# A change to a kernel

A Trainium2 kernel in raw Bass. Each change is traced through the code before it is run; then its result is given, and at the end why.

## The inputs

From the reference program:

~~~python
kernel_name = 'mk_xattn_ffn_d2_seqx_r4_6a32d1'
~~~

The reference program's inputs, by name, type and shape:

~~~text
x: float32 [2, 1024, 256]
ctx_1024: float32 [2, 154, 256]
fside_BxSxS2_0: float32 [2, 1024, 154]
mask_BxSxS2_ik0: int32 [2, 1024, 154]
L0_xattn_wq: float32 [256, 256]
L0_xattn_bq: float32 [256]
L0_xattn_wk: float32 [256, 256]
L0_xattn_bk: float32 [256]
L0_xattn_wv: float32 [256, 256]
L0_xattn_bv: float32 [256]
L0_xattn_wo: float32 [256, 256]
L0_xattn_bo: float32 [256]
L0_ffn_gate_w: float32 [8, 256]
L0_ffn_wg: float32 [8, 1024, 256]
L0_ffn_wu: float32 [8, 1024, 256]
L0_ffn_wd: float32 [8, 256, 1024]
L1_xattn_Wq: float32 [256, 256]
L1_xattn_bq: float32 [256]
L1_xattn_Wk: float32 [256, 256]
L1_xattn_bk: float32 [256]
L1_xattn_Wv: float32 [256, 256]
L1_xattn_bv: float32 [256]
L1_xattn_beta_risk: float32 []
L1_xattn_beta_prio: float32 []
L1_xattn_beta_impl: float32 []
L1_ffn_Wg: float32 [8, 256]
L1_ffn_W1: float32 [8, 256, 1024]
L1_ffn_W2: float32 [8, 512, 256]
~~~

## The kernel

This version passes the check below. Parts that the changes do not touch are left out, as marked.

~~~python
from contextlib import ExitStack
import concourse.bass as bass
from concourse import mybir
ALU = mybir.AluOpType
ACT = mybir.ActivationFunctionType
AX = mybir.AxisListType.X
F32, F16, BF16 = mybir.dt.float32, mybir.dt.float16, mybir.dt.bfloat16
I32, U32 = mybir.dt.int32, mybir.dt.uint32
P = 128
D = 256
KC = D // P
H = 16
DK = D // H
B = 2
E = 8
TOP = 2
N = 2048
NT = N // P
GT = 4
NG = NT // GT
GW = GT * P
# ... lines 22 to 27 left out
BLK = 256
REGION = N + BLK
MAXBLK = N * TOP // BLK + E
AHEAD = MAXBLK + 2
# ... lines 32 to 34 left out
CH = 1024
STAGES = 3
# ... lines 37 to 40 left out
RW = 2 * D + 8
TOKEN, SECOND, GAIN, FIRST = range(D, D + 4)
# ... lines 43 to 48 left out
    def settle(self):
        self.eng.wait_ge(self.sem, self.n)
def two_layers(nc, a, out):
    with ExitStack() as ctx:
        def sb(name, shape, dt=F32):
            return ctx.enter_context(nc.sbuf_tensor(name, shape, dt))
        sems = {}
        def S(name):
            if name not in sems:
                sems[name] = ctx.enter_context(nc.semaphore(name))
            return sems[name]
        ps = ctx.enter_context(nc.psum_tensor("ps", [P, 8, 512], F32))
        psh = ps[:, :, :].bitcast(F16)
        psb = ps[:, :, :].bitcast(BF16)
        rows = nc.dram_tensor("rows", (E * REGION, RW // 2), F32, kind="Internal").ap()
        q_out = nc.dram_tensor("q_out", (NG, 2, D, GW), F16, kind="Internal").ap()
        k_out = nc.dram_tensor("k_out", (B, 2, D, SK), F16, kind="Internal").ap()
        attended = nc.dram_tensor("attended", (N, D), F32, kind="Internal").ap()
        WS = 6144
        probs = sb("probs", [P, 2 * 20 * GW], F16)
        keys = sb("keys", [P, B * 2 * H * SK], F16)
        expo = sb("expo", [P, 2 * 4 * GW], F16)
        queries = sb("queries", [P, 2 * KC * GW], F16)
        qs1 = sb("qs1", [P, 8 * GW], F16)
        inbox = sb("inbox", [P, 2 * 2 * 1664], F16)
        heads = sb("heads", [P, 2 * 2048], F16)
        def part(arena, at, shape, dt=F32, rows=P):
            size = 1
            for n in shape[1:]:
                size *= n
            width = size * (1 if dt in (F16, BF16) else 2)
            v = arena[0:rows, at:at + width]
            if dt != F16:
                v = v.bitcast(dt)
            if len(shape) > 2:
                names = "abcdef"[:len(shape) - 1]
                v = v.rearrange("p (" + " ".join(names) + ") -> p " + " ".join(names), **dict(zip(names[1:], shape[2:])))
            return v, at + width
        ident = sb("ident", [P, P])
        identb = sb("identb", [P, P], BF16)
        identh = sb("identh", [P, P], F16)
        earlier = sb("earlier", [P, P], BF16)
        onesb = sb("onesb", [P, P], BF16)
        mean = sb("mean", [P, P])
        iota_i = sb("iota_i", [P, AHEAD], I32)
        iota = sb("iota", [P, AHEAD])
        iota8 = iota[:, 0:8]
        head_of = sb("head_of", [P, 8], F16)
        quad_of = sb("quad_of", [P, 4], F16)
# ... lines 98 to 100 left out
        zeros = sb("zeros", [P, RW])
# ... lines 102 to 104 left out
        slot0 = sb("slot0", [P, 2, WS], F16)
        early = slot0[:, 0, :]
        ctxT, at = part(early, 0, [P, B, KC, SK])
        ctxR, at = part(early, at, [P, B, KC, 4, QW])
        w_sb = {n: sb("w_" + n, [P, KC, D]) for n in ("wq", "wo", "Wq")}
        for n in ("wk", "wv"):
            w_sb[n], at = part(early, at, [P, KC, D])
        k_parts = [part(early, at, [P, KC, 2, SK], F16)[0], part(heads, 0, [P, KC, 2, SK], F16)[0]]
# ... lines 113 to 118 left out
        qs0, at = part(slot0[:, 1, :], 0, [P, 8 * GW], F16)
        v_tmp, at = part(slot0[:, 1, :], at, [P, D])
# ... lines 121 to 127 left out
        mask_raw, at = part(inbox, 0, [P, GT, SK], I32)
        maskT_raw, at = part(inbox, at, [P, GW], I32)
        maskR_raw, at = part(inbox, at, [QW, GW], I32, rows=QW)
        penalties = sb("penalties", [P, NT * SK], F16)
        pen, _ = part(penalties, 0, [P, NT, SK], BF16)
        turned_masks = sb("turned_masks", [P, NG * GW], F16)
        penT, _ = part(turned_masks, 0, [P, NG, GW], BF16)
        edge = sb("edge", [P, NG, GW], BF16)
        k_blk, k_at = part(keys, 0, [P, B, H, SK], F16)
        k_main, k_at = part(keys, k_at, [P, B, H, KM], F16)
        k_rest = sb("k_rest", [P, B, 4, 2 * P], F16)
        v_ext = sb("v_ext", [P, B, H, VW], F16)
        v_rem = sb("v_rem", [P, B, 4, 4, VW], F16)
        ctx1, at = part(heads, 0, [P, B, KC, SK])
        folded, at = part(heads, at, [P, B, KC, SE])
        bq_rep, at = part(heads, at, [P, KC, P])
        shift, at = part(turned_masks, 0, [P, B, SK])
        bv_rep, _ = part(turned_masks, at, [P, KC, P])
        v_sum, _ = part(turned_masks, at, [P, B, DE])
        gate_v = sb("gate_v", [P, KC, E])
# ... lines 148 to 159 stand in the diff
        for n in ("Wk", "Wv"):
            w_sb[n], at = part(qs1, at, [P, KC, D])
        q_hi, at = part(queries, 0, [P, KC, GW], F16)
        q_lo, at = part(queries, at, [P, KC, GW], F16)
        mx = sb("mx", [P, GT, H])
        nm = sb("nm", [P, GT, 2 * H], BF16)
        e_ring, _ = part(expo, 0, [P, 4, GW])
        p_hi, at = part(probs, 0, [P, 20, GW], F16)
        p_lo, _ = part(probs, at, [P, 20, GW], F16)
        o_lo, at = part(heads, 0, [P, 2, 8, DK])
        o_sum, at = part(heads, at, [P, 2, 8, DK])
        o_n, at = part(heads, at, [P, GT, D])
        rden = sb("rden", [P, 2, 8])
        oT, at = part(heads, at, [P, 2, D])
        att, at = part(expo, 0, [P, 2, GT, SK])
        k1T, _ = part(expo, at, [P, B, KC, SK])
        pT, at = part(queries, 0, [P, 2, GW], F16)
        pTr, at = part(queries, at, [QW, 2, GW], F16, rows=QW)
        mx1 = sb("mx1", [P, 2, GT])
        den1 = sb("den1", [P, 2, GT])
        rd1 = sb("rd1", [P, GT])
        passed, at = part(queries, 0, [1, AHEAD, E], rows=1)
        skipped, at = part(queries, at, [1, E], rows=1)
        row_of, at = part(queries, at, [1, AHEAD], rows=1)
        in_use, at = part(queries, at, [1, AHEAD], rows=1)
# ... lines 185 to 190 stand in the diff
        ix8 = sb("ix8", [P, GT, 8], U32)
        dv = sb("dv", [P, GT])
        ev = sb("ev", [P, GT])
        dn = sb("dn", [P, GT])
        sel = sb("sel", [P, GT, E])
# ... lines 196 to 208 left out
        row_to = sb("row_to", [P, 2], I32)
        slot_s = sb("slot_s", [P, NT, TOP], I32)
# ... lines 211 to 215 left out
        table = [sb("table0", [1, 96], I32), sb("table1", [1, 96], I32)]
        stage, _ = part(inbox, 0, [P, STAGES, CH])
        slot1, at = part(probs, 0, [P, 2, WS], F16)
        w_hl = [slot0, slot1]
        h_hi, at = part(probs, at, [P, 8, BLK], F16)
        h_lo, at = part(probs, at, [P, 8, BLK], F16)
        s_act, at = part(probs, at, [P, 2, 2 * BLK])
        x_raw, at = part(probs, at, [P, 2, RW], F16)
        w_sb["WvT"], _ = part(probs, 2 * WS, [P, KC, D])
        v_hl, at = part(probs, 2 * WS, [P, B, 2, DE], F16)
        v_rest, at = part(probs, at, [QW, B, 2, DE], F16, rows=QW)
        xTs = (xT, xTr)
        h32, keys_at = part(keys, keys_at, [P, 2, 2 * BLK])
        xbT, keys_at = part(keys, keys_at, [P, 2, KC, BLK], F16)
# ... lines 230 to 232 left out
        L = [Layer(), Layer()]
        for n, l in enumerate(L):
            l.n, l.r = n, f"r{n}"
            l.I = (1024, 512)[n]
            l.lg = lambda g: ps[:, 6 if g == NG - 1 else 0, 0:GT * E]
            l.pos = lambda g, n=n: ps[:, 6, DE:DE + GT * E] if n else ps[:, 3 if g < 2 else 1, 0:GT * E]
            l.hc = l.I // P
            l.pairs = l.hc // 2
# ... lines 241 to 246 stand in the diff
            l.gate_col = lambda kc, c, n=n: (kc * 1024 + c * P)
            l.up_col = lambda kc, c, n=n: ((2048, 512)[n] + kc * 1024 + c * P)
            l.down_at = (4096, 2048)[n]
            l.beside = (([0], [1], [2], [3], [4, 5]), ([0], [1, 2], []))[n]
        def weighed(t, a, b):
# ... lines 252 to 256 left out
        L[0].chunks = [(a[w], 1024 * i, 2048 * n + 1024 * i) for n, w in enumerate(("wg", "wu", "wd")) for i in range(2)]
        L[1].chunks = [(a["W1"], 0, 0), (a["W1"], 1024, 1024), (a["W2"], 0, 2048)]
# ... lines 259 to 263 left out
        def _(sp):
# ... lines 265 to 269 left out
            sp.dma_start(x[:, 0:GT, :], a["x"][0:GW, :].rearrange("(t p) d -> p t d", p=P)).then_inc(S("ld_x0"), 16)
            sp.dma_start(w_sb["wq"][:, :, :], a["wq"].rearrange("(k p) n -> p k n", p=P)).then_inc(S("ld_wq"), 16)
            def load_masks(g):
                b, q0 = g // 2, (g % 2) * GW
                sp.dma_start(mask_raw[:, :, :], a["mask"][g * GW:(g + 1) * GW, :].rearrange("(t p) s -> p t s", p=P)).then_inc(S("ld_mask"), 16)
                sp.dma_start(maskT_raw[:, :], a["maskT"][b, 0:KM, q0:q0 + GW]).then_inc(S("ld_mask"), 16)
                sp.dma_start(maskR_raw[0:KR, :], a["maskT"][b, KM:SK, q0:q0 + GW]).then_inc(S("ld_mask"), 16)
            load_masks(0)
            sp.dma_start(x[:, GT:2 * GT, :], a["x"][GW:2 * GW, :].rearrange("(t p) d -> p t d", p=P)).then_inc(S("ld_x1"), 16)
# ... lines 279 to 313 left out
            for g in (2, 3):
                sp.dma_start(x[:, g * GT:(g + 1) * GT, :],
                             a["x"][g * GW:(g + 1) * GW, :].rearrange("(t p) d -> p t d", p=P)).then_inc(S(f"ld_x{g}"), 16)
# ... lines 317 to 330 left out
            def keep_rows(l, g, signal):
                sp.dma_start(l.sums[g * GW:(g + 1) * GW, :].rearrange("(t p) d -> p t d", p=P), x[:, g * GT:(g + 1) * GT, :]).then_inc(S(signal), 16)
# ... lines 333 to 335 left out
            def fetch(l, e, n):
                src, col, _ = l.chunks[n]
                k = len(l.chunks)
                if isinstance(e, int):
                    if e * k + n >= STAGES:
                        sp.wait_ge(S(f"w_ready{l.n}"), e * k + n - STAGES + 1)
                    w = src[e]
                else:
                    sp.wait_ge(S(f"w_ready{l.n}"), e * k + n - STAGES + 1)
                    w = src[bass.ds(e, 1), :, :].rearrange("e p n -> (e p) n")
                sp.dma_start(stage[:, n % STAGES, :], w[:, col:col + CH]).then_inc(S(f"staged_{n}"), 16)
            def clear_padding(l):
                def clear(e, signal):
                    row = sp.value_load(table[l.n][0:1, bass.ds(e + TB_PAD, 1)], min_val=0, max_val=E * REGION - BLK)
                    sp.dma_start(rows[bass.ds(row, BLK), :].rearrange("(p s) d -> p (s d)", p=P),
# ... lines 351 to 359 stand in the diff
            sp.wait_ge(S("mask_used"), 3 * NG)
            stack_queries(3)
            k0 = len(L[0].chunks)
            for n in range(STAGES):
                fetch(L[0], 0, n)
# ... lines 365 to 367 left out
            for n in range(STAGES, k0):
                fetch(L[0], 0, n)
# ... lines 370 to 380 left out
            for n in range(STAGES):
                fetch(L[0], 1, n)
            sp.dma_start(w_sb["Wv"][:, :, :], a["Wv"].rearrange("(k p) n -> p k n", p=P)).then_inc(S("ld_v1"), 16)
            sp.dma_start(brow["Bv"][:, :], a["Bv"].unsqueeze(0).broadcast_to([P, D])).then_inc(S("ld_v1"), 16)
            for n in range(STAGES, k0):
                fetch(L[0], 1, n)
            with sp.Fori(2, E) as e:
                for n in range(k0):
                    fetch(L[0], e, n)
            sp.wait_ge(S("w_ready0"), E * k0)
            for n in range(len(L[1].chunks)):
                fetch(L[1], 0, n)
            added(L[0])
# ... lines 394 to 399 stand in the diff
            clear_padding(L[1])
            with sp.Fori(L[1].early, E) as e:
                for n in range(len(L[1].chunks)):
                    fetch(L[1], e, n)
# ... lines 404 to 406 left out
        def _(pool):
# ... lines 408 to 411 left out
            ch(pool.affine_select(out=ident[:, :], in_=ident[:, :], compare_op=ALU.not_equal, fill=1.0, base=0,
                                  pattern=[[-1, P]], channel_multiplier=1))
            ch(pool.affine_select(out=earlier[:, :], in_=identb[:, :], compare_op=ALU.is_gt, fill=0.0, base=0,
                                  pattern=[[1, P]], channel_multiplier=-1))
# ... lines 416 to 419 left out
            ch(pool.iota(iota_i[:, :], pattern=[[1, AHEAD]], base=0, channel_multiplier=0))
            ch.settle()
            ch(pool.tensor_copy(iota[:, :], iota_i[:, :]))
# ... lines 423 to 434 left out
            def spread_bias():
                pool.wait_ge(S("ld_bo"), 16)
                rest = bo_f
                for n in range(3):
                    ch(pool.tensor_copy(bo_p[n][:, :], rest[:, :]))
                    ch.settle()
                    if n < 2:
                        ch(pool.tensor_tensor(bo_r[:, :], rest[:, :], bo_p[n][:, :], ALU.subtract))
# ... lines 443 to 450 left out
            for g in range(NG):
# ... lines 452 to 454 left out
                if g == 1:
                    ch(pool.memset(zeros[:, :], 0.0))
                    ch.settle()
                    pool.memset(zeros[:, :].rearrange("p (s d) -> p s d", s=2)[:, :, TOKEN].bitcast(I32), FAR).then_inc(S("zeros_set"), 1)
# ... lines 459 to 463 left out
            def low_parts(l, e, slot, chunks):
                k = len(l.chunks)
                for n in chunks:
                    at = l.chunks[n][2]
                    pool.wait_ge(S(f"w_hi{l.n}"), e * k + n + 1)
                    w = l.w(slot)
                    pool.tensor_tensor(w[:, 1, at:at + CH], stage[:, n % STAGES, :], w[:, 0, at:at + CH],
                                       ALU.subtract).then_inc(S(f"w_ready{l.n}"), 1)
            def add_results(l, e):
# ... lines 473 to 475 left out
                with pool.Fori(first, end) as g:
                    wait_counted(pool, S(r + "_carried"), g + 1)
                    pool.tensor_copy(row_to[:, :], carried[:, bass.ds(g, 1), :, 1].bitcast(I32).rearrange("p b h -> p (b h)")).then_inc(S(r + "_to"), 1)
                    wait_counted(pool, S(r + "_to"), g + 1)
                    wait_counted(pool, S(r + "_y"), g + 2)
                    for hf in range(2):
                        pool.indirect_dma_start(
                            out=l.sums, out_offset=bass.IndirectOffsetOnAxis(ap=row_to[:, hf:hf + 1], axis=0),
                            in_=yb[:, hf, :], in_offset=None, bounds_check=N - 1, oob_is_err=False,
# ... lines 485 to 487 left out
            def scale_phi():
# ... lines 489 to 491 left out
                ch(pool.tensor_tensor(betas[:, 3:4], betas[:, 3:4], betas[:, 2:3], ALU.subtract))
# ... lines 493 to 508 left out
            def scatter(l, g):
                r = l.r
                pool.wait_ge(S(r + "_xp"), g + 1)
                pool.wait_ge(S(r + "_slot"), g + 1)
                for t in range(GT):
# ... lines 514 to 528 stand in the diff
                    ch.settle()
                    ins = pool.tensor_tensor(to[:, t, D:2 * D], xln[:, t, :], to[:, t, 0:D], ALU.subtract)
                    if t < GT - 1:
                        ch(ins)
                ins.then_inc(S(r + "_xp"), 1)
            spread_bias()
            for g in range(NG):
                split_rows(L[0], g)
                scatter(L[0], g)
                if g == 1:
                    pool.wait_ge(S("a0_st"), 20 * (NG - 1))
# ... lines 540 to 547 stand in the diff
        def _(pe):
            def mm(o, l, r, start, stop, **kw):
                return pe.matmul(o, l, r, start=start, stop=stop, **kw)
            def project_keys(wn, ctxT, bank):
                for b in range(B):
# ... lines 553 to 700 left out
            turn("a0", 0, xln, done=2)
            project_q("a0", 0, w_sb["wq"])
            for n in range(12):
                score_max(0, n)
                if n == 2:
                    pe.wait_ge(S("k_split"), B)
                    turn("a0", 1, xln, 4, done=3)
# ... lines 708 to 711 left out
            for g in range(NG):
                more = g + 1 < NG
                for u in range(20):
# ... lines 715 to 724 left out
                    if g + 2 < NG and u == 13:
                        pe.wait_ge(S("a0_mx"), 12 * (g + 1) + 11)
                        turn("a0", g + 2, xln, done=g + 4)
# ... lines 728 to 761 left out
            def experts(l):
# ... lines 763 to 799 left out
                with pe.Fori(0, E // l.slots) as pr:
                    for slot in range(l.slots):
                        packed = pe.value_load(tb[0:1, bass.ds(pr * l.slots + slot + TB_PACKED, 1)], min_val=0, max_val=PACK * 2 * PACK)
                        first, end, half = packed // (2 * PACK), packed // 2 % PACK, packed % 2
                        wait_counted(pe, S(f"w_ready{l.n}"), (pr * l.slots + slot + 1) * len(l.chunks))
                        wh, wl = l.w(slot)[:, 0, :], l.w(slot)[:, 1, :]
# ... lines 806 to 843 left out
            def turn_tokens(g):
# ... lines 845 to 851 left out
                pe.wait_ge(S(f"ld_x{g}"), 32)
# ... lines 853 to 864 left out
            def turn_weights(g):
                pe.wait_ge(S("a1_p"), GT * (g + 1))
                if g:
                    pe.wait_ge(S("a1_plo"), g)
                for t in range(GT):
                    pe.transpose(ps[:, 4, t * P:(t + 1) * P], att[:, g % 2, t, 0:KM], ident[:, :])
                for t in range(GT):
                    last = pe.transpose(ps[0:KR, 5, t * P:(t + 1) * P], att[:, g % 2, t, KM:SK], ident[:, :])
                last.then_inc(S("a1_pT_ps"), 1)
            def weigh_tokens(g):
                pe.wait_ge(S("a1_plo"), g + 1)
                pe.wait_ge(S("t1_out"), min(g + 3, NG))
                if g:
                    pe.wait_ge(S("a1_x"), GT * g)
                    pe.wait_ge(S("r1_lg"), g)
                if g >= 2:
                    pe.wait_ge(S("r1_slot"), g - 1)
                b = g // 2
                for t in range(GT):
                    o, tk = weighed(t, 0, DE), slice(t * P, (t + 1) * P)
                    mm(o, pT[:, 0, tk], v_hl[:, b, 0, :], True, False)
                    mm(o, pT[:, 0, tk], v_hl[:, b, 1, :], False, False)
                    mm(o, pT[:, 1, tk], v_hl[:, b, 0, :], False, False)
                    mm(o, pTr[0:KR, 0, tk], v_rest[0:KR, b, 0, :], False, False)
                    mm(o, pTr[0:KR, 0, tk], v_rest[0:KR, b, 1, :], False, False)
                    last = mm(o, pTr[0:KR, 1, tk], v_rest[0:KR, b, 0, :], False, True)
                last.then_inc(S("a1_o_ps"), 1)
            project_weighed_values()
            turn_tokens(0)
            score_tokens(0)
            turn_tokens(1)
            score_tokens(1)
# ... lines 897 to 911 stand in the diff
            route_positions(L[1], 3)
            route_counts(L[1])
            experts(L[1])
        @block.scalar
        def _(act):
            def x_evac(c, g, dst, bank=0):
                act.wait_ge(S(c + "_xT_ps"), g + 1)
                act.copy(dst[:, :, :], ps[:, bank:bank + 2, :]).then_inc(S(c + "_xT"), 1)
# ... lines 920 to 928 left out
            def high_part(l, e, slot, n):
                at = l.chunks[n][2]
                act.wait_ge(S(f"staged_{n}"), (e + 1 + l.n * E) * 16)
                act.copy(l.w(slot)[:, 0, at:at + CH], stage[:, n % STAGES, :]).then_inc(S(f"w_hi{l.n}"), 1)
            def normalise(c, g, done, tiles=range(GT)):
                act.wait_ge(S(c + "_nb"), done)
                for t in tiles:
                    n = g * GT + t
                    ins = act.activation(xln[:, t, :], x[:, n, :], ACT.Identity, bias=nb[c][:, n:n + 1], scale=ry[c][:, n:n + 1])
# ... lines 938 to 943 left out
            def rows_turned(g, tiles, bank, turned):
                cols = slice(tiles.start * P, tiles.stop * P)
                act.wait_ge(S("r0_xT_ps"), turned)
                act.copy(xT[:, :, cols], ps[:, bank:bank + 2, cols]).then_inc(S("r0_xT"), 1)
            def out_turned(g, j):
# ... lines 949 to 951 left out
                act.copy(oT[:, :, :], ps[:, out_bank(g), :]).then_inc(S("a0_oT"), 1)
            def low_outputs(g, t):
# ... lines 954 to 960 left out
                act.copy(o_lo[:, :, :, :], ps[:, at:at + 2, 0:8 * VW].rearrange("p b (h v) -> p b h v", v=VW)[:, :, :, DK + 1:VW]).then_inc(S("a0_olo"), 1)
            def maxima_turned(g):
                act.wait_ge(S("a0_mT_ps"), g + 1)
                act.copy(edge[QW:QW + 2 * H, g, :], psb[QW:QW + 2 * H, 2, 0:GW]).then_inc(S("a0_mT"), 1)
# ... lines 965 to 973 left out
            for g in range(NG):
                more = g + 1 < NG
                for u in range(21):
# ... lines 977 to 981 left out
                    if u:
                        act.wait_ge(S("a0_exp"), 20 * g + u)
                        act.copy(p_hi[:, u - 1, :], e_ring[:, (u - 1) % 4, :]).then_inc(S("a0_phi"), 1)
# ... lines 985 to 999 left out
                    if g == NG - 2 and u in (4, 7, 9):
                        high_part(L[0], 0, 0, (4, 7, 9).index(u))
# ... lines 1002 to 1019 left out
            for n in range(STAGES, len(L[0].chunks)):
                high_part(L[0], 0, 0, n)
# ... lines 1022 to 1035 left out
            def experts(l):
# ... lines 1037 to 1041 left out
                def load(g):
                    row = act.value_load(tb[0:1, bass.ds(g + TB_ROW, 1)], min_val=0, max_val=E * REGION - BLK)
                    act.dma_start(x_raw[:, :, :].bitcast(F32), rows[bass.ds(row, BLK), :].rearrange("(h p) d -> p h d", p=P)).then_inc(S(r + "_xraw"), 16)
                def one_block(g, coming=None):
                    def split(step):
                        if coming:
                            for n in l.beside[step]:
                                high_part(l, *coming, n)
                    for j in range(pairs + 1):
# ... lines 1051 to 1055 left out
                        if j:
                            act.wait_ge(S(r + "_h32"), n + 2)
                            act.copy(h_hi[:, 2 * j - 2:2 * j, :].rearrange("p c t -> p (c t)"), h32[:, (j - 1) % 2, :]).then_inc(S(r + "_hh"), 1)
# ... lines 1059 to 1088 left out
                with act.Fori(0, E // l.slots - 1) as pr:
                    for slot in range(l.slots):
                        blocks_of(pr * l.slots + slot, (pr * l.slots + slot + l.early, (slot + l.early) % l.slots))
                for e in range(E - l.slots, E):
                    blocks_of(e, (e + l.early, (e + l.early) % l.slots) if e + l.early < E else None)
# ... lines 1094 to 1096 left out
            for n in range(len(L[1].chunks)):
                high_part(L[1], 0, 0, n)
            def tokens_turned(g):
# ... lines 1100 to 1102 left out
                act.copy(xTs[g % 2][:, :, :], ps[:, 0:2, :]).then_inc(S("t1_out"), 1)
# ... lines 1104 to 1108 left out
            def weights_turned(g):
                act.wait_ge(S("a1_pT_ps"), g + 1)
                if g:
                    act.wait_ge(S("a1_o_ps"), g)
                act.copy(pT[:, 0, :], ps[:, 4, :]).then_inc(S("a1_pT"), 1)
                act.copy(pTr[0:KR, 0, :], ps[0:KR, 5, :]).then_inc(S("a1_pT"), 1)
            def tokens_normalised(g):
# ... lines 1116 to 1121 stand in the diff
            weights_turned(0)
            tokens_turned(2)
            exponentials(1)
            weights_turned(1)
            tokens_turned(3)
            tokens_normalised(0)
# ... lines 1128 to 1133 stand in the diff
            weights_turned(3)
            tokens_normalised(2)
# ... lines 1136 to 1143 stand in the diff
            ch = Chain(dve, S("dve_step"))
            def moments(c, t0, n):
                for t in range(n):
                    ch(dve.bn_stats(stats[:, t, :], x[:, t0 + t, :]))
                ch.settle()
# ... lines 1149 to 1154 stand in the diff
                ch.settle()
                ch(dve.tensor_scalar(y.bitcast(I32), v.bitcast(I32), -0.5, 1597463007.0, ALU.mult, ALU.add))
                ch.settle()
                for step in range(3):
                    ch(dve.tensor_tensor(r, y, y, ALU.mult))
                    ch.settle()
                    ch(dve.scalar_tensor_tensor(r, r, -0.5, v, ALU.mult, ALU.mult))
                    ch.settle()
                    last = dve.scalar_tensor_tensor(y, r, 1.5, y, ALU.add, ALU.mult)
                    if step < 2:
                        ch(last)
                        ch.settle()
                return last
            def scale_and_shift(c, t0, n):
                ch(inverse_root(c, t0, n))
                ch.settle()
                dve.scalar_tensor_tensor(nb[c][:, t0:t0 + n], mv[c][:, t0:t0 + n, 0], -1.0, ry[c][:, t0:t0 + n],
                                         ALU.mult, ALU.mult).then_inc(S(c + "_nb"), 1)
# ... lines 1173 to 1192 left out
            moments("a0", 0, GT)
            scale_and_shift("a0", 0, GT)
            dve.wait_ge(S("a0_nb"), 1)
            for t in range(2):
                ins = dve.tensor_scalar(xln[:, t, :], x[:, t, :], mv["a0"][:, t, 0:1], ry["a0"][:, t:t + 1], ALU.subtract, ALU.mult)
# ... lines 1198 to 1200 left out
            def key_parts(b):
                for oc in range(KC):
# ... lines 1203 to 1205 left out
                    ins = dve.scalar_tensor_tensor(kt[:, oc, 1, :], kp, bk, kt[:, oc, 0, :], ALU.add, ALU.subtract)
# ... lines 1207 to 1217 left out
            def value_parts(b, rem):
# ... lines 1219 to 1230 left out
                ins = dve.tensor_tensor(to[:, :, DK + 1:VW], vh, to[:, :, 0:DK], ALU.subtract)
# ... lines 1232 to 1245 left out
            dve.wait_ge(S("ld_x1"), 16)
            moments("a0", GT, GT)
            scale_and_shift("a0", GT, GT)
# ... lines 1249 to 1267 left out
            def weighed_value_parts():
                dve.wait_ge(S("ld_v1"), 2 * 16)
                dve.wait_ge(S("kv_ps"), 5)
                for rem, to, n in ((0, v_hl, P), (1, v_rest, KR)):
# ... lines 1272 to 1278 left out
                    ins = dve.tensor_tensor(to[0:n, :, 1, :], v_sum[0:n, :, :], to[0:n, :, 0, :], ALU.subtract)
# ... lines 1280 to 1283 left out
            def q_low(g):
                for oc in range(KC):
# ... lines 1286 to 1288 left out
                    dve.scalar_tensor_tensor(q_lo[:, oc, :], ps[:, q_bank(g) + oc, :], bcol["bq"][:, oc:oc + 1], q_hi[:, oc, :],
                                             ALU.add, ALU.subtract).then_inc(S("a0_qlo"), 1)
# ... lines 1291 to 1311 left out
            def negate(g):
# ... lines 1313 to 1317 left out
                dve.scalar_tensor_tensor(nm[:, :, H:2 * H], mx[:, :, :], -1.0, nm[:, :, 0:H], ALU.mult, ALU.subtract).then_inc(S("a0_nm"), 1)
# ... lines 1319 to 1327 left out
            def choose(l, g):
                r = l.r
                tg = slice(g * GT, (g + 1) * GT)
                if l.n == 0:
                    take_logits(l, g)
                dve.wait_ge(S(r + "_lg"), g + 1)
                for t in range(GT):
                    ch(dve.max(mx8[:, t, :], lg[:, t, :]))
                ch.settle()
                for t in range(GT):
                    ch(dve.max_index(ix8[:, t, :], mx8[:, t, :], lg[:, t, :]))
                ch(dve.tensor_tensor(dv[:, :], mx8[:, :, 1], mx8[:, :, 0], ALU.subtract))
                ch.settle()
                if l.n == 0:
                    difference(l, g)
                ch(dve.tensor_copy(idxf[:, tg, :], ix8[:, :, 0:TOP]))
                ch.settle()
                ch(dve.tensor_tensor(oh[:, tg, :, :], iota8[:, :].unsqueeze(1).unsqueeze(1).broadcast_to([P, GT, TOP, E]),
                                     idxf[:, tg, :].unsqueeze(3).broadcast_to([P, GT, TOP, E]), ALU.is_equal))
                ch.settle()
                ch(dve.tensor_tensor(sel[:, :, :], oh[:, tg, 0, :], oh[:, tg, 1, :], ALU.add))
                ch.settle()
                ch(dve.tensor_copy(selb[:, :, :], sel[:, :, :]))
                ch(dve.tensor_reduce(gsum[:, :], sel[:, :, :].rearrange("p t e -> p e t"), AX, ALU.add))
                ch.settle()
                dve.tensor_tensor(cumb[:, g + 1, :], cumb[:, g, :], gsum[:, :], ALU.add).then_inc(S(r + "_sel"), 1)
            def place(l, g):
                r = l.r
                tg = slice(g * GT, (g + 1) * GT)
                dve.wait_ge(S(r + "_pos_ps"), g + 1)
                pos = l.pos(g).rearrange("p (t e) -> p t e", e=E)
                ch(dve.tensor_tensor(ohp[:, tg, :, :], oh[:, tg, :, :], pos.unsqueeze(2).broadcast_to([P, GT, TOP, E]), ALU.mult))
                ch.settle()
                ch(dve.tensor_reduce(posk[:, :, :], ohp[:, tg, :, :], AX, ALU.add))
# ... lines 1362 to 1370 stand in the diff
                if l.n:
                    ch(dve.tensor_scalar(drop[:, :, :], posk[:, :, :], float(l.cap), None, ALU.is_ge))
                ch(dve.scalar_tensor_tensor(to, idxf[:, tg, :], float(REGION), posk[:, :, :], ALU.mult, ALU.add))
                ch.settle()
                ch(dve.tensor_tensor(beside[:, :, SECOND], dn[:, :], ev[:, :], ALU.mult))
                if l.n:
                    ch(dve.scalar_tensor_tensor(slot_s[:, tg, :], drop[:, :, :], float(FAR), slotf[:, tg, :], ALU.mult, ALU.add))
                ch.settle()
                dve.tensor_tensor(beside[:, :, GAIN], dn[:, :], beside[:, :, SECOND], ALU.subtract).then_inc(S(r + "_slot"), 1)
            def count(l):
# ... lines 1381 to 1396 left out
                ch(dve.tensor_tensor(blk_passed[:, :, :], iota[:, :].unsqueeze(2).broadcast_to([P, AHEAD, E]),
# ... lines 1398 to 1400 left out
                ch(dve.tensor_tensor(passed[:, :, :], iota[0:1, :].unsqueeze(2).broadcast_to([1, AHEAD, E]),
                                     be.unsqueeze(1).broadcast_to([1, AHEAD, E]), ALU.is_ge))
                ch(dve.tensor_scalar(skipped[:, :], nblk[0:1, :], float(-BLK), float(REGION), ALU.mult, ALU.add))
                ch(dve.tensor_tensor(first_block[:, :], be, nblk[0:1, :], ALU.subtract))
                ch(dve.scalar_tensor_tensor(room[:, :], nblk[0:1, :], float(BLK), cnt[0:1, :], ALU.mult, ALU.subtract))
                ch(dve.tensor_scalar(in_use[:, :], iota[0:1, :], blk_end[0:1, 7:8], None, ALU.is_lt))
                ch(dve.scalar_tensor_tensor(tb[0:1, TB_PAD:TB_PAD + E], iota8[0:1, :], float(REGION), cnt[0:1, :], ALU.mult, ALU.add))
# ... lines 1408 to 1414 left out
                ch(dve.scalar_tensor_tensor(row_of[:, :], iota[0:1, :], float(BLK), row_of[:, :], ALU.mult, ALU.add))
# ... lines 1416 to 1424 left out
            for g in range(NG):
                more = g + 1 < NG
                for u in range(20):
                    dve.wait_ge(S("a0_phi"), 20 * g + u + 1)
                    dve.tensor_tensor(p_lo[:, u, :], e_ring[:, u % 4, :], p_hi[:, u, :], ALU.subtract).then_inc(S("a0_plo"), 1)
# ... lines 1430 to 1433 left out
                    if g == 0 and u in (1, 2):
                        dve.wait_ge(S(f"ld_x{u + 1}"), 16)
                        moments("a0", (u + 1) * GT, GT)
                    if g == 0 and u == 3:
                        scale_and_shift("a0", 2 * GT, 2 * GT)
                    if g == 0 and u in (14, 16):
                        key_blocks(1, (u - 14) // 2)
                    if g == 0 and u == 19:
                        dve.wait_ge(S("kv_ps"), 3)
                        dve.tensor_tensor(gate[:, :, :, :], gate[:, :, :, :],
                                          ps[:, 6, 0:2 * E].rearrange("p (n e) -> p n e", n=2).unsqueeze(2).broadcast_to([P, 2, KC, E]),
                                          ALU.subtract).then_inc(S("kv_done"), 1)
# ... lines 1446 to 1449 left out
                    if g and u == 12:
                        dve.wait_ge(S("a0_x"), 2 * g)
                        moments("r0", (g - 1) * GT, GT)
                    if g and u == 14:
                        scale_and_shift("r0", (g - 1) * GT, GT)
# ... lines 1455 to 1457 left out
                if g:
                    choose(L[0], g - 1)
                head_outputs(g, 1)
                head_outputs(g, 2)
                if g:
                    place(L[0], g - 1)
# ... lines 1464 to 1467 left out
            moments("r0", (NG - 1) * GT, 2)
            update(NG - 1, 1)
            dve.wait_ge(S("a0_x"), 2 * NG)
            moments("r0", (NG - 1) * GT + 2, 2)
            scale_and_shift("r0", (NG - 1) * GT, GT)
            choose(L[0], NG - 1)
            place(L[0], NG - 1)
            repeat_columns()
            count(L[0])
            def experts(l):
# ... lines 1478 to 1481 left out
                def turned(g):
# ... lines 1483 to 1486 left out
                    dve.scalar_tensor_tensor(share[:, :], raw[:, :, FIRST], expert_of[:, bass.ds(g, 1)], raw[:, :, GAIN], ALU.is_equal,
                                             ALU.mult).then_inc(S(r + "_share"), 1)
                    dve.tensor_copy(own[:, :, 1].bitcast(I32), raw[:, :, TOKEN].bitcast(I32))
                    wait_counted(dve, S(r + "_share"), g + 2)
# ... lines 1491 to 1499 stand in the diff
                        if j < pairs:
                            dve.wait_ge(S(r + "_s"), n + 1)
                            dve.wait_ge(S(r + "_gu_ps"), n * 2 + 2)
                            dve.wait_ge(S(r + "_h"), n + 1)
                            dve.tensor_tensor(h32[:, j % 2, :], s_act[:, j % 2, :], ps[:, 2 * (j % 2) + 1, :], ALU.mult).then_inc(S(r + "_h32"), 1)
                        if j:
# ... lines 1506 to 1508 left out
                            dve.tensor_tensor(h_lo[:, 2 * j - 2:2 * j, :].rearrange("p c t -> p (c t)"), h32[:, (j - 1) % 2, :],
                                              h_hi[:, 2 * j - 2:2 * j, :].rearrange("p c t -> p (c t)"), ALU.subtract).then_inc(S(r + "_h"), 1)
                            if coming:
                                for c in l.beside[j - 1]:
                                    low_part(*coming, c)
                    turned(g + 1)
                    if coming:
                        for c in l.beside[pairs]:
                            low_part(*coming, c)
# ... lines 1518 to 1526 left out
                        with dve.Fori(first, end) as g:
                            one_block(g)
                if l.n == 0:
                    for n in range(STAGES, len(l.chunks)):
# ... lines 1531 to 1539 stand in the diff
                        blocks_of(pr * l.slots + slot, (pr * l.slots + slot + l.early, (slot + l.early) % l.slots))
# ... lines 1541 to 1552 stand in the diff
                dve.wait_ge(S("a1_s_ps"), g + 1)
                s4 = ps[:, 2:4, 0:2 * SE].rearrange("p a (b s) -> p a b s", s=SE)
                ch(dve.tensor_copy(lg_x[:, g % 2, :, :].rearrange("p (a b) e -> p a b e", a=2), s4[:, :, :, SK:SE]))
                ch.settle()
                for t in range(GT):
                    n = g * GT + t
                    ins = dve.scalar_tensor_tensor(att[:, g % 2, t, 0:SK], s4[:, t // 2, t % 2, 0:SK], ry["a1"][:, n:n + 1],
                                                   phi[:, n, :], ALU.mult, ALU.add)
                    if t < GT - 1:
                        ch(ins)
                ins.then_inc(S("a1_att"), 1)
                ch.settle()
                dve.wait_ge(S("a1_att"), g + 1)
                ch(dve.tensor_reduce(mx1[:, g % 2, :], att[:, g % 2, :, 0:SK], AX, ALU.max))
                ch.settle()
                dve.tensor_scalar(mx1[:, g % 2, :], mx1[:, g % 2, :], -1.0, None, ALU.mult).then_inc(S("a1_nm"), 1)
            def low_weights(g):
                dve.wait_ge(S("a1_pT"), 2 * (g + 1))
                ch(dve.tensor_tensor(pT[:, 1, :], ps[:, 4, :], pT[:, 0, :], ALU.subtract))
                dve.tensor_tensor(pTr[0:KR, 1, :], ps[0:KR, 5, :], pTr[0:KR, 0, :], ALU.subtract).then_inc(S("a1_plo"), 1)
            def attended_rows(g):
                dve.wait_ge(S("a1_p"), GT * (g + 1))
                ch(dve.reciprocal(rd1[:, :], den1[:, g % 2, :]))
                ch.settle()
                dve.wait_ge(S("a1_o_ps"), g + 1)
                for t in range(GT):
                    n = g * GT + t
                    dve.scalar_tensor_tensor(x[:, n, :], weighed(t, 0, D), rd1[:, t:t + 1], x[:, n, :],
                                             ALU.mult, ALU.add).then_inc(S("a1_x"), 1)
                for t in range(GT):
                    ins = dve.scalar_tensor_tensor(lg[:, t, :], weighed(t, D, DE), rd1[:, t:t + 1], lg_x[:, g % 2, t, :], ALU.mult, ALU.add)
                    if t < GT - 1:
                        ch(ins)
# ... lines 1586 to 1628 stand in the diff
    import numpy as np
    import concourse.bacc as bacc
    from concourse.bass_utils import run_bass_kernel_spmd
    i = {k: np.asarray(v) for k, v in inputs.items()}
    def by_row_chunk(w):
# ... lines 1634 to 1665 left out
~~~

## The check

Each version is built for the chip and then run in the instruction-level simulator with its race detector on. The run must end, and the outputs must be finite and agree with the reference within bounds. A version can fail by a data race, a semaphore race, a deadlock, NaN or inf, wrong values, a read of memory that it has not written, or a refusal by the build. The simulator fills memory that was never written with NaN and refuses most reads of bytes that still belong to an earlier tile. The race detector takes semaphore waits and drains, with what follows from them, as order. Queue order serves between TensorE's matmuls and transposes, except in the row-tile case below; on another engine it does not order a compute instruction's write after an earlier compute instruction's read, whatever the distance. It also counts as data races, when nothing orders them, two engines on one PSUM bank and 32-partition quadrant, reads included; two matmuls from different row tiles of one tiling mode into one bank and quadrant; and two Pool instructions in which different Q7 cores both read or both write the same 16 partitions, the cores being counted from each operand's start partition. A wait on an engine's compute instruction covers its earlier compute instructions. Most reads of SBUF or PSUM bytes last written under another tensor's name are refused, padding included.

## Change 1, to the kernel above

~~~diff
--- before.py
+++ after.py
@@ -148,12 +148,12 @@
         gate_b = sb("gate_b", [P, E])
         lg_x = sb("lg_x", [P, 2, GT, E])
         wq_mean = sb("wq_mean", [P, KC])
-        stats = sb("stats", [P, 2 * GT, 6])
+        stats = sb("stats", [P, 3 * GT, 6])
         mv = {c: sb("mv_" + c, [P, NT, 2]) for c in ("a0", "r0", "a1", "r1")}
-        ve = sb("ve", [P, 2 * GT])
+        ve = sb("ve", [P, 3 * GT])
         ry = {c: sb("ry_" + c, [P, NT]) for c in ("a0", "r0", "a1", "r1")}
         nb = {c: sb("nb_" + c, [P, NT]) for c in ("a0", "r0", "r1")}
-        rt = sb("rt", [P, 2 * GT])
+        rt = sb("rt", [P, 3 * GT])
         xln = sb("xln", [P, GT, D])
         xT = sb("xT", [P, KC, GW])
         xTr, at = part(qs1, 0, [P, KC, GW])
@@ -185,6 +185,7 @@
         first_block, at = part(queries, at, [1, E], rows=1)
         room, at = part(queries, at, [1, E], rows=1)
         xps = [sb("xp", [P, GT, RW], F16), part(penalties, 0, [P, GT, RW], F16)[0]]
+        xps += [part(probs, n * GT * RW, [P, GT, RW], F16)[0] for n in range(2)]
         beside_row = [o[:, :, :].bitcast(F32) for o in xps]
         lg = sb("lg", [P, GT, E])
         mx8 = sb("mx8", [P, GT, 8])
@@ -241,6 +242,7 @@
             l.sums = (attended, out)[n]
             l.slots = (2, 4)[n]
             l.early = (1, 2)[n]
+            l.held = (2, 4)[n]
             l.w = (lambda slot: w_hl[slot], lambda slot: w_hl[slot // 2][:, :, slot % 2 * WS // 2:][:, :, 0:WS // 2])[n]
             l.cap = (N, N * TOP * 5 // 4 // E)[n]
             l.act = (ACT.Silu, ACT.Gelu)[n]
@@ -351,9 +353,6 @@
                                  zeros[:, :]).then_inc(S(signal), 16)
                 sp.wait_ge(S(l.r + "_table"), 1)
                 clear(0, l.r + "_padded_first")
-                if l.n:
-                    for n in range(len(l.chunks)):
-                        fetch(l, 1, n)
                 with sp.Fori(1, E) as e:
                     clear(e, l.r + "_padded")
             stack_queries(2)
@@ -394,6 +393,8 @@
             for g in range(NG):
                 sp.dma_start(x[:, g * GT:(g + 1) * GT, :],
                              attended[g * GW:(g + 1) * GW, :].rearrange("(t p) d -> p t d", p=P)).then_inc(S(f"ld_x{g}"), 16)
+            for n in range(len(L[1].chunks)):
+                fetch(L[1], 1, n)
             for g in range(NG):
                 sp.wait_ge(S("a1_x"), GT * (g + 1))
                 keep_rows(L[1], g, "r1_kept")
@@ -514,15 +515,17 @@
                     for k in range(TOP):
                         pool.indirect_dma_start(
                             out=rows, out_offset=bass.IndirectOffsetOnAxis(ap=slot_s[:, g * GT + t, k:k + 1], axis=0),
-                            in_=beside_row[g % 2][:, t, :], in_offset=None, bounds_check=E * REGION - 1,
+                            in_=beside_row[g % l.held][:, t, :], in_offset=None, bounds_check=E * REGION - 1,
                             oob_is_err=False).then_inc(S(f"{r}_scattered{g % 2}"), 16)
+            def number_rows(l, g):
+                ch(pool.iota(beside_row[g % l.held][:, :, TOKEN].bitcast(I32), pattern=[[P, GT]], base=g * GW, channel_multiplier=1))
             def split_rows(l, g):
                 r, to = l.r, xps[g % 2]
                 if g >= 2:
                     pool.wait_ge(S(f"{r}_scattered{g % 2}"), 16 * GT * TOP * (g // 2))
-                if l.n == 0 and g == 1:
+                if g == 1:
                     pool.wait_ge(S("a0_mx"), 12 * NG)
-                ch(pool.iota(beside_row[g % 2][:, :, TOKEN].bitcast(I32), pattern=[[P, GT]], base=g * GW, channel_multiplier=1))
+                number_rows(l, g)
                 for t in range(GT):
                     pool.wait_ge(S(r + "_ln"), GT * g + t + 1)
                     ch(pool.tensor_copy(to[:, t, 0:D], xln[:, t, :]))
@@ -540,8 +543,11 @@
                     low_parts(L[0], 0, 0, range(0, STAGES))
             scale_phi()
             rest_of_experts(L[0])
+            pool.wait_ge(S("r0_down"), 1)
             for g in range(NG):
-                split_rows(L[1], g)
+                number_rows(L[1], g)
+            ch.settle()
+            for g in range(NG):
                 scatter(L[1], g)
             rest_of_experts(L[1])
         @block.tensor
@@ -897,15 +903,15 @@
             turn_weights(0)
             turn_tokens(2)
             weigh_tokens(0)
+            turn_weights(1)
             score_tokens(2)
-            turn_weights(1)
             turn_tokens(3)
+            weigh_tokens(1)
             route_positions(L[1], 0)
-            weigh_tokens(1)
+            turn_weights(2)
             score_tokens(3)
-            turn_weights(2)
+            weigh_tokens(2)
             route_positions(L[1], 1)
-            weigh_tokens(2)
             turn_weights(3)
             route_positions(L[1], 2)
             weigh_tokens(3)
@@ -1116,6 +1122,11 @@
                 if g:
                     act.wait_ge(S("r1_xp"), g)
                 normalise("r1", g, g + 1)
+                act.wait_ge(S("r1_ln"), GT * (g + 1))
+                act.copy(xps[g][:, :, 0:D], xln[:, :, :]).then_inc(S("r1_xhi"), 1)
+            def coming_high_parts(e):
+                for n in range(len(L[1].chunks)):
+                    high_part(L[1], e, e, n)
             tokens_turned(0)
             tokens_turned(1)
             exponentials(0)
@@ -1128,6 +1139,7 @@
             gates(L[1], 0)
             exponentials(2)
             weights_turned(2)
+            coming_high_parts(1)
             tokens_normalised(1)
             gates(L[1], 1)
             exponentials(3)
@@ -1136,8 +1148,6 @@
             gates(L[1], 2)
             tokens_normalised(3)
             gates(L[1], 3)
-            for n in range(len(L[1].chunks)):
-                high_part(L[1], 1, 1, n)
             experts(L[1])
         @block.vector
         def _(dve):
@@ -1149,6 +1159,13 @@
                 for t in range(n):
                     ch(dve.bn_aggr(mv[c][:, t0 + t, :], stats[:, t, :]))
                 ch.settle()
+            def low_part_of(l, e, slot, n):
+                at, w = l.chunks[n][2], l.w(slot)
+                dve.wait_ge(S(f"w_hi{l.n}"), e * len(l.chunks) + n + 1)
+                dve.tensor_tensor(w[:, 1, at:at + CH], stage[:, n % STAGES, :], w[:, 0, at:at + CH], ALU.subtract).then_inc(S(f"w_ready{l.n}"), 1)
+            def coming_low_parts(e):
+                for n in range(len(L[1].chunks)):
+                    low_part_of(L[1], e, e, n)
             def inverse_root(c, t0, n):
                 y, v, r = ry[c][:, t0:t0 + n], ve[:, 0:n], rt[:, 0:n]
                 ch(dve.tensor_scalar(v, mv[c][:, t0:t0 + n, 1], EPS, None, ALU.add))
@@ -1362,9 +1379,9 @@
                 dve.wait_ge(S(r + "_e"), g + 1)
                 ch(dve.tensor_scalar(dn[:, :], ev[:, :], 1.0, None, ALU.add))
                 ch.settle()
-                if g >= 2:
+                if g >= l.held:
                     dve.wait_ge(S(f"{r}_scattered{g % 2}"), 16 * GT * TOP * (g // 2))
-                beside = beside_row[g % 2]
+                beside = beside_row[g % l.held]
                 ch(dve.reciprocal(dn[:, :], dn[:, :]))
                 ch(dve.tensor_copy(beside[:, :, FIRST], idxf[:, tg, 0]))
                 to = slot_s[:, tg, :] if l.n == 0 else slotf[:, tg, :]
@@ -1491,9 +1508,7 @@
                     dve.tensor_tensor(own[:, :, 0], share[:, :], raw[:, :, SECOND], ALU.add).then_inc(S(r + "_carried"), 1)
                 raw = x_raw[:, :, :].bitcast(F32)
                 def low_part(e, slot, n):
-                    at, w = l.chunks[n][2], l.w(slot)
-                    dve.wait_ge(S(f"w_hi{l.n}"), e * len(l.chunks) + n + 1)
-                    dve.tensor_tensor(w[:, 1, at:at + CH], stage[:, n % STAGES, :], w[:, 0, at:at + CH], ALU.subtract).then_inc(S(f"w_ready{l.n}"), 1)
+                    low_part_of(l, e, slot, n)
                 def one_block(g, coming=None):
                     for j in range(pairs + 1):
                         n = g * pairs + j
@@ -1531,9 +1546,7 @@
                         low_part(0, 0, n)
                     folded_keys()
                 else:
-                    for e in range(l.early):
-                        for n in range(len(l.chunks)):
-                            low_part(e, e, n)
+                    coming_low_parts(1)
                 turned(0)
                 with dve.Fori(0, E // l.slots - 1) as pr:
                     for slot in range(l.slots):
@@ -1541,12 +1554,6 @@
                 for e in range(E - l.slots, E):
                     blocks_of(e, (e + l.early, (e + l.early) % l.slots) if e + l.early < E else None)
             experts(L[0])
-            def root_of(c, g, n):
-                moments(c, g * GT, n * GT)
-                if c == "a1":
-                    ch(inverse_root(c, g * GT, n * GT))
-                else:
-                    scale_and_shift(c, g * GT, n * GT)
             def logits(g):
                 if g >= 2:
                     dve.wait_ge(S("a1_pT_ps"), g - 1)
@@ -1586,43 +1593,41 @@
                 ins.then_inc(S("r1_lg"), 1)
                 ch.settle()
                 dve.wait_ge(S("a1_x"), GT * (g + 1))
-            def root_and_difference(g):
-                root_of("r1", g, 1)
+            def root_of_rows(g):
+                moments("r1", g * GT, GT)
+                scale_and_shift("r1", g * GT, GT)
+            def gate_difference(g):
                 dve.wait_ge(S("r1_nb"), g + 1)
                 difference(L[1], g)
+            def low_rows(g):
+                dve.wait_ge(S("r1_xhi"), g + 1)
+                dve.tensor_tensor(xps[g][:, :, D:2 * D], xln[:, :, :], xps[g][:, :, 0:D], ALU.subtract).then_inc(S("r1_xp"), 1)
             weighed_value_parts()
             dve.wait_ge(S("phi_set"), 1)
             dve.wait_ge(S("ld_x0"), 32)
-            root_of("a1", 0, 1)
+            moments("a1", 0, GT)
+            ch(inverse_root("a1", 0, GT))
+            for g in (1, 2):
+                dve.wait_ge(S(f"ld_x{g}"), 32)
+                moments("a1", g * GT, GT)
             logits(0)
-            dve.wait_ge(S("ld_x1"), 32)
-            root_of("a1", 1, 1)
+            dve.wait_ge(S("ld_x3"), 32)
+            moments("a1", 3 * GT, GT)
+            ch(inverse_root("a1", GT, 3 * GT))
+            logits(1)
             low_weights(0)
-            logits(1)
-            attended_rows(0)
-            choose(L[1], 0)
-            low_weights(1)
-            root_and_difference(0)
-            for g in (2, 3):
-                dve.wait_ge(S(f"ld_x{g}"), 32)
-            root_of("a1", 2, 2)
-            logits(2)
-            attended_rows(1)
-            place(L[1], 0)
-            choose(L[1], 1)
-            low_weights(2)
-            root_and_difference(1)
-            logits(3)
-            attended_rows(2)
-            place(L[1], 1)
-            choose(L[1], 2)
-            low_weights(3)
-            root_and_difference(2)
-            attended_rows(3)
-            place(L[1], 2)
-            choose(L[1], 3)
-            root_and_difference(3)
-            place(L[1], 3)
+            coming_low_parts(0)
+            for g in range(NG):
+                attended_rows(g)
+                root_of_rows(g)
+                if g + 1 < NG:
+                    low_weights(g + 1)
+                choose(L[1], g)
+                gate_difference(g)
+                low_rows(g)
+                if g + 2 < NG:
+                    logits(g + 2)
+                place(L[1], g)
             count(L[1])
             experts(L[1])
 def kernel(**inputs):
~~~

### Trace

1. Hunks in order.
- `stats`, `ve`, `rt` grow to 3*GT.
- `xps[2]`, `xps[3]` are carved from `probs` at 0 and GT*RW.
- `l.held = (2, 4)`.
- SP: `fetch(L[1], 1, n)` leaves `clear_padding` and follows the `ld_x` reloads.
- Pool: `scatter` indexes by `g % l.held`. New `number_rows`. Layer 1 drops `split_rows` and runs four iotas after `r0_down >= 1`.
- PE: layer-1 calls reordered.
- ACT: copy into `xps[g]` with new `r1_xhi`. `coming_high_parts(1)` moves to follow `weights_turned(2)`.
- DVE: `low_part_of`, `coming_low_parts`, `place` keyed by `held`, `low_rows` raising `r1_xp`, new main order.

2. Aliasing in `probs`. RW = 520, so GT*RW = 2080. `xps[2]` covers elements 0..2079 and `xps[3]` covers 2080..4159. `slot1` is `part(probs, 0, [P, 2, WS])`, elements 0..12287. For layer 1, `l.w(slot)` is `w_hl[slot // 2]` cut at `slot % 2 * 3072`.
- Slot 2 high half: 0..3071. Slot 3 high half: 3072..6143. Both overlap the new tiles.
- Slots 0 and 1 lie in `slot0`, so the early experts do not.
- `v_hl` starts at 2*WS = 12288, clear of both tiles.

3. Do the Pool iotas overtake layer-0 weight reads? Expert 7 of layer 0 uses slot 7 % 2 = 1, which is `slot1`. Its high gate and up columns 0..4095 and down columns from 4096 overlap `xps[2]` and `xps[3]`. TOKEN is fp32 column 256, fp16 element 512 of each row, inside the gate weights. The new wait is `r0_down >= 1`, and before it stands `rest_of_experts(L[0])`. Where `r0_down` is raised is left out. `add_results` waits `r0_y >= g + 2` for each block, which lies downstream of that block's matmuls, if `rest_of_experts` calls it for the last expert. Not decidable from the printed lines; a wait was placed at this spot.

4. Does expert 2's high part overwrite `xps[2]` and `xps[3]` during the scatters? In `experts(L[1])`, `blocks_of(0, (2, 2))` writes slot 2 by `high_part`. The indirect DMAs read `xps[2]` and `xps[3]` until `r1_scattered0` and `r1_scattered1` reach 256 each. ACT's `load(g)` reads `rows`, which needs those completions, but the waits are in the left-out lines 1037 to 1088. Open. The same holds for DVE's low half at 6144 and above, which does not overlap in any case.

5. Staging. `stage[:, n % 3]` is reused per expert, with k = 3. `fetch(L[1], 1, n)` waits `w_ready1 >= 3 + n - 3 + 1`, that is 1, 2, 3. These come from `coming_low_parts(0)`, which waits `w_hi1 >= 1..3`; ACT raises them in `high_part(L[1], 0, 0, n)` before `tokens_turned(0)`. DVE reaches that point needing `ld_v1`, `kv_ps >= 5`, `phi_set`, `ld_x`, `a1_s_ps >= 2` and `a1_pT >= 2`, none behind the fetch in SP's queue. `keep_rows` then follows. `coming_high_parts(1)` waits `staged_n >= (1+1+8)*16 = 160`. This is met by the tenth fetch per name, as before. `coming_low_parts(1)` waits `w_hi1 >= 4..6` and brings `w_ready1` to 6, so `fetch` for e = 2 (waits 4..6) proceeds. `staged_n` increments stay ordered through `w_ready1`. No cycle.

6. Deadlock walk across PE, ACT and DVE.
- PE `turn_weights(0)` needs `exponentials(0)` from `logits(0)`. `weigh_tokens(0)` needs `a1_plo >= 1` and `t1_out >= 3`. ACT runs `weights_turned(0)`, `tokens_turned(2)`, and DVE's `logits(1)` needs only `score_tokens(1)`. All met.
- `turn_weights(1)`: `a1_p >= 8`, `a1_plo >= 1`. ACT `weights_turned(1)` waits `a1_o_ps >= 1`, met.
- `score_tokens(2)` writes banks 2:4 read by `logits(1)`, already run on DVE.
- `weigh_tokens(1)`: `a1_plo >= 2` from `low_weights(1)`, `t1_out >= 4` from `tokens_turned(3)`, which precedes `tokens_normalised(0)`. DVE `low_rows(0)`, after `gate_difference(0)`, needs `r1_xhi >= 1`, from `tokens_normalised(0)`, which needs `r1_nb >= 1`. Met.
- `logits(2)`, then `place(0)` needs `route_positions(0)`, after `weigh_tokens(1)`, and `gates(0)`. Met.
- `turn_weights(2)` needs `exponentials(2)`. ACT `weights_turned(2)` waits `a1_o_ps >= 2`, and DVE `low_weights(2)` follows `attended_rows(1)`.
- `tokens_normalised(1)` waits `r1_xp >= 1`, from `low_rows(0)`. `logits(3)` needs `score_tokens(3)`, which follows `turn_weights(2)`.
- `weigh_tokens(2)` waits `r1_slot >= 1`; `place(1)` needs `route_positions(1)` after it. `weigh_tokens(3)` waits `r1_slot >= 2`, from `place(1)`. `place(2)` needs `route_positions(2)`, after `turn_weights(3)`, gated by `a1_plo >= 3` and `exponentials(3)`.
No cycle in the printed waits. The waits inside `score_tokens`, `route_positions` and `gates` are left out.

7. PSUM bank 6. `l.pos` for layer 1 is `ps[:, 6, DE:DE+32]`; `weighed` is left out and may use bank 6. `route_positions(0)` now follows `weigh_tokens(1)`. DVE's readers are `place(0)` and then `attended_rows(1)`. `attended_rows(1)` waits `a1_o_ps >= 2`, which does not cover the route matmuls, but `place(0)` before it waits `r1_pos_ps >= 1`, so they have finished. `place(g)` reads pos while PE may write `weigh_tokens(g+2)`: that waits `r1_slot >= g+1`, which closes it. `route_positions(1)` follows `weigh_tokens(2)`; `place(1)` waits for it before `attended_rows(2)` reads. `route_positions(2)` precedes `weigh_tokens(3)` and needs `choose(2)`, which follows `attended_rows(2)`. `place(2)` against `weigh_tokens(3)`: that waits only `r1_slot >= 2`, so they may overlap if `weighed` shares bank 6. The old order had the same PE tail, with `attended_rows(3)` before `place(2)`, which ordered it through `a1_o_ps >= 4`. Now `place(2)` comes before `attended_rows(3)`, and that cover is lost.

8. Following step 7. `place(2)` waits `r1_pos_ps >= 3` and `r1_e >= 3`. `weigh_tokens(3)` waits `a1_plo >= 4` (`low_weights(3)`, before `choose(2)`), `a1_x >= 12`, `r1_lg >= 3`, `r1_slot >= 2`. Neither side waits on the other. Which banks does `weighed` use? DE exceeds 256, so two outputs of DE columns exceed 512: four tiles spread over several banks. Banks 0:2 serve `turn_tokens`, 2:4 the scores, 4:6 the transposes. The wait `t1_out >= min(g+3, 4)` in `weigh_tokens` shows banks 0:2 are used, leaving 6 and 7 for the other two tiles. The offset `DE` in `l.pos` and the `r1_slot >= g - 1` wait both point to `weighed` filling columns 0..DE of bank 6. So PE writes bank 6 in `weigh_tokens(3)` while DVE reads it in `place(2)`. The Trainium skill, PSUM — Partial Sum Buffer, states that disjoint columns of one bank and quadrant still collide. ACT `gates(2)` raising `r1_e` has no printed wait on `a1_o_ps >= 4`; `weights_turned(3)` waits only 3.

9. Remaining. `stats` reuse in `moments` is settled by the chain. `inverse_root("a1", 4, 12)` fits 12 columns. `xln` reuse: `low_rows` waits `r1_xhi`, covering ACT's read, before `r1_xp`. `xps[1]` in `penalties` against `phi` is left out.

10. Weighing. No build refusal or deadlock is found. The unordered pair on bank 6, `weigh_tokens(3)` against `place(L[1], 2)`, is a bank conflict the detector should report, resting on the inferred bank of `weighed`. Steps 3 and 4 are lesser possible races. Forecast: a data race.

Verdict before the run: it fails with a data race (chance of passing: 27 in 100).

### Result

The version failed with a data race.

~~~text
PsumBankConflict: PSUM bank conflict (core 0): DVE READ(ps) and the earlier PE WRITE(ps) both use PSUM bank 6, partitions 0-31, and nothing orders them: the earlier instruction is PE instruction #4621 and engine DVE is only synchronized with PE instructions through #4618.
Prior Instruction I-3718 :  PE Matmult out=[dt.float32@ps_set+3072:[[4096, 128], [1, 264]]] in=[dt.float16@probs_set+12816:[[20480, 128], [1, 264]], dt.float16@queries_set+512:[[2048, 128], [1, 128]]] start_tensor_calc=False stop_tensor_calc=False tile_size=(128, 128) tile_position=(0, 0) 
Current Instruction I-9825 : DVE TensorTensor wait:S[r1_pos_ps]>=3 out=[dt.float32@ohp_set+128:[[256, 128], [1, 64]]] in=[dt.float32@oh_set+128:[[256, 128], [1, 64]], dt.float32@ps_set+3336:[[4096, 128], [8, 4], [0, 2], [1, 8]]] op=AluOpType.mult  update:S[dve_step]++1
~~~

## Why change 1 failed

Another version passed the same check. Against the failing version:

~~~diff
--- before.py
+++ after.py
@@ -913,8 +913,8 @@
             weigh_tokens(2)
             route_positions(L[1], 1)
             turn_weights(3)
+            weigh_tokens(3)
             route_positions(L[1], 2)
-            weigh_tokens(3)
             route_positions(L[1], 3)
             route_counts(L[1])
             experts(L[1])
@@ -1619,8 +1619,10 @@
             coming_low_parts(0)
             for g in range(NG):
                 attended_rows(g)
+                if g == NG - 2:
+                    low_weights(g + 1)
                 root_of_rows(g)
-                if g + 1 < NG:
+                if g + 1 < NG - 1:
                     low_weights(g + 1)
                 choose(L[1], g)
                 gate_difference(g)
~~~

The message pairs the DVE `tensor_tensor` of `place(L[1], 2)` (wait `r1_pos_ps >= 3`, read at `ps_set+3336`) with a PE matmul writing 264 columns at `ps_set+3072`. 3072 = 6*512 is column 0 of bank 6, and 3336 = 3072 + 264 is `l.pos`, `ps[:, 6, DE:DE + GT * E]`. The matmul reads `probs_set+12816` = 2*WS + 2*264, which is `v_hl[:, 1, 0, :]`, and is issued after `route_positions(L[1], 2)`, so it belongs to `weigh_tokens(3)`.

`weigh_tokens(3)` waits `r1_slot >= 2`, which covers `place(1)` only. `place(2)` waits `r1_pos_ps >= 3`, which covers PE only through `route_positions(L[1], 2)`. In the original kernel `attended_rows(3)`, with `a1_o_ps >= 4`, stood before `place(L[1], 2)`. The new loop puts it after.

The rule, stated in the check and in the Trainium skill, PSUM — Partial Sum Buffer: two engines on one bank and quadrant collide even on disjoint columns.

The repair moves `weigh_tokens(3)` ahead of `route_positions(L[1], 2)`. Matmuls complete in program order, so `r1_pos_ps >= 3` now covers it: a real cure. The earlier `low_weights(g + 1)` is not needed for this order, since `low_weights(3)` already preceded `choose(L[1], 2)`.

A chip would be harmed when the two overlap: that page reports `PSUM_COLLISION` and wrong data for the reader (not run).

The trace in hindsight. Steps 7 and 8 decided it: the lost cover of `a1_o_ps >= 4` and the unordered pair `weigh_tokens(3)` against `place(2)`. One remark of step 3 is false: the TOKEN words do not all lie inside the gate weights (columns 0..2047). Those at elements 512, 1032 and 1552 do; those at 2072, 2592, 3112 and 3632 lie in the up weights, and the one at 4152 lies in the down weights. It did not bear on the verdict.

Step 8 inferred bank 6 and DE > 256 from `l.pos` and the waits, `weighed` being left out; the message confirms both (offset 3072, DE = 264). Its "6 and 7" for the other tiles stays a guess for bank 7.

Steps 3, 4, 6 and 9 rested on left-out lines. The passing version keeps the `probs` aliasing of steps 3 and 4 unchanged, so the check does not object to it; that settles nothing about the chip.

To carry over. When DVE calls are reordered around PE phases that share a PSUM bank, list for each PSUM read which wait covered every PE write to that bank, including waits inherited from an earlier call on the same engine, and test the last trips by hand. Disjoint columns of one bank and quadrant give no protection.
